# A change to a kernel

A Trainium2 kernel in Tile for eight cores. Each change is traced through the code before it is run; then its result is given, and at the end why.

## The inputs

From the reference program:

~~~python
kernel_name = 'mk_early_fusion_d1_tok_img1024_r4_64d3b9'
~~~

The reference program's inputs, by name, type and shape, before any split over the cores:

~~~text
x: bfloat16 [8, 512, 256, 4]
txt: bfloat16 [8, 77, 256]
L0_tok_weight: bfloat16 [256, 4]
L0_tok_weighted_sum: bfloat16 [256, 256]
L0_attn_in_proj_weight: bfloat16 [768, 256]
L0_attn_in_proj_bias: bfloat16 [768]
L0_attn_logit_scale: bfloat16 [16, 1, 1]
L0_attn_head_scale: bfloat16 [16, 1, 1]
L0_attn_out_w: bfloat16 [256, 256]
L0_attn_out_b: bfloat16 [256]
L0_ffn_gamma1: bfloat16 [256]
L0_ffn_Wq: bfloat16 [256, 256]
L0_ffn_bq: bfloat16 [256]
L0_ffn_Wdown: bfloat16 [256, 64]
L0_ffn_bdown: bfloat16 [64]
L0_ffn_Wup: bfloat16 [64, 512]
L0_ffn_bup: bfloat16 [512]
L0_ffn_Wo: bfloat16 [256, 256]
L0_ffn_bo: bfloat16 [256]
L0_ffn_gamma2: bfloat16 [256]
L0_ffn_Wg: bfloat16 [256, 8]
L0_ffn_bg: bfloat16 [8]
L0_ffn_We: bfloat16 [8, 256, 256]
~~~

## The kernel

This version passes the check below.

~~~python
import math
import numpy as np
import ml_dtypes
import concourse.bass as bass
import concourse.tile as tile
from concourse import mybir
F32 = mybir.dt.float32
BF16 = mybir.dt.bfloat16
AF = mybir.ActivationFunctionType
OP = mybir.AluOpType
AX = mybir.AxisListType
NEG = -1.0e30
NT = 5
SKEW = 3
GROUPS = [list(range(8))]
def input_shard_spec():
    return {"x": (None, ("core_a", "core_b", "hbm"), None, None)}
def _const_table():
    t = np.zeros((128, 128 + 128 + 64 + 256), np.float32)
    t[:, 0:128] = np.eye(128)
    t[:, 128:256] = 1.0
    p = np.arange(128)
    n4 = (p % 32) // 8
    par = (p % 32) // 16
    for c in range(4):
        t[:, 256 + c] = (n4 == c) * 1.0
        t[:, 272 + c] = np.where(n4 == c, 0.0, NEG)
    for c in range(2):
        t[:, 288 + c] = (par == c) * 1.0
        t[:, 304 + c] = np.where(par == c, 0.0, NEG)
    for c in range(2):
        for h in range(16):
            t[h, 320 + c * 128:320 + (c + 1) * 128] = (h == c * 8 + p // 16) * 1.0
    return t.astype(ml_dtypes.bfloat16)
def kernel(tc, ins, outs):
    nc = tc.nc
    out = outs[0]
    x = ins["x"]
    txt = ins["txt"]
    from contextlib import ExitStack
    with ExitStack() as st:
        cp = st.enter_context(tc.tile_pool(name="consts", bufs=1))
        wk = st.enter_context(tc.tile_pool(name="work", bufs=3))
        ev = st.enter_context(tc.tile_pool(name="evd", bufs=1, space=bass.MemoryType.DRAM))
        dp = st.enter_context(tc.tile_pool(name="dram", bufs=5, space=bass.MemoryType.DRAM))
        pt = st.enter_context(tc.tile_pool(name="ptr", bufs=2, space=bass.MemoryType.PSUM))
        pm = st.enter_context(tc.tile_pool(name="pmm", bufs=3, space=bass.MemoryType.PSUM))
        ps = st.enter_context(tc.tile_pool(name="psc", bufs=2, space=bass.MemoryType.PSUM))
        pa = st.enter_context(tc.tile_pool(name="pav", bufs=1, space=bass.MemoryType.PSUM))
        def ct(shape, dt, name):
            return cp.tile(shape, dt, name=name)
        def wt(shape, dt, name, bufs=None):
            return wk.tile(shape, dt, name=name, tag=name)
        def psum_t():
            return pt.tile([128, 1024], BF16, name="trp", tag="trp")
        def psum_m():
            return pm.tile([128, 512], F32, name="mmp", tag="mmp")
        nc.scalar.preload_act_table_set("natural_log_exp_and_others")
        pid = nc.sync.partition_id()
        cst = ct([128, 576], BF16, "cst")
        ctab = nc.inline_tensor(_const_table(), name="ctab")
        nc.sync.dma_start(cst[:], ctab[:])
        ident = cst[:, 0:128]
        ones = cst[:, 128:256]
        ht = [ct([128, 256], BF16, "htxt")]
        nc.gpsimd.memset(ht[0][:], 0.0)
        start = nc.s_assert_within(pid * 10 - (pid // 7) * 3, 0, 67)
        nc.sync.dma_start(ht[0][0:80, :], txt[:, bass.ds(start, 10), :].rearrange("b n f -> n b f"))
        def rows128(name):
            return ins[name][:, :].rearrange("(c p) f -> p c f", p=128)
        def rowload(eng, dst, src):
            eng.dma_start(dst, src.rearrange("(a f) -> a f", a=1))
        def colload(eng, dst, src):
            eng.dma_start(dst, src.rearrange("(c p) -> p c", p=128))
        win_raw = ct([128, 6, 256], BF16, "win_raw")
        ws_raw = ct([128, 2, 256], BF16, "ws_raw")
        tw_raw = ct([128, 2, 4], BF16, "tw_raw")
        wout_raw = ct([128, 2, 256], BF16, "wout_raw")
        w2 = ct([128, 2, 768], BF16, "w2")
        wdown_raw = ct([128, 2, 64], BF16, "wdown_raw")
        wup_raw = ct([65, 512], BF16, "wup_raw")
        wo = ct([128, 2, 256], BF16, "wo")
        wg = ct([128, 2, 8], BF16, "wg")
        we = ct([128, 8, 2, 256], BF16, "we")
        brow = ct([128, 1288], BF16, "brow")
        obrow = ct([128, 512], BF16, "obrow")
        bvc = ct([128, 2], BF16, "bvc")
        bdown = ct([65, 1], BF16, "bdown")
        gam_raw = ct([128, 4], BF16, "gam_raw")
        ls_raw = ct([1, 16], BF16, "ls_raw")
        hs_col = ct([16, 1], BF16, "hs_col")
        xs = []
        for tt in range(4):
            xs.append(ct([128, 1024], BF16, f"x{tt}"))
        def xload(tt):
            nc.sync.dma_start(xs[tt][:], x[:, tt * 16:(tt + 1) * 16, :, :].rearrange("b n i d -> n b (i d)"))
        nc.gpsimd.memset(brow[:], 0.0)
        nc.gpsimd.memset(obrow[:], 0.0)
        nc.gpsimd.memset(bdown[:], 1.0)
        nc.scalar.dma_start(win_raw[:], rows128("L0_attn_in_proj_weight"))
        nc.scalar.dma_start(ws_raw[:], rows128("L0_tok_weighted_sum"))
        nc.scalar.dma_start(tw_raw[:], rows128("L0_tok_weight"))
        xload(0)
        rowload(nc.gpsimd, brow[0:1, 0:512], ins["L0_attn_in_proj_bias"][0:512])
        nc.gpsimd.dma_start(ls_raw[:], ins["L0_attn_logit_scale"][:, :, :].rearrange("h a b -> (a b) h"))
        nc.gpsimd.dma_start(hs_col[:], ins["L0_attn_head_scale"][:, :, :].rearrange("h a b -> h (a b)"))
        nc.sync.dma_start(wout_raw[:], rows128("L0_attn_out_w"))
        xload(1)
        rowload(nc.gpsimd, obrow[0:1, 0:256], ins["L0_attn_out_b"][:])
        colload(nc.gpsimd, bvc[:], ins["L0_attn_in_proj_bias"][512:768])
        nc.sync.dma_start(w2[:, :, 0:256], rows128("L0_ffn_Wq"))
        nc.sync.dma_start(wdown_raw[:], rows128("L0_ffn_Wdown"))
        nc.sync.dma_start(wup_raw[0:64, :], ins["L0_ffn_Wup"][:, :])
        nc.gpsimd.dma_start(bdown[0:64, :], ins["L0_ffn_bdown"][:].rearrange("(p a) -> p a", a=1))
        rowload(nc.gpsimd, wup_raw[64:65, :], ins["L0_ffn_bup"][:])
        rowload(nc.gpsimd, brow[0:1, 512:768], ins["L0_ffn_bq"][:])
        colload(nc.gpsimd, gam_raw[:, 0:2], ins["L0_ffn_gamma1"][:])
        xload(2)
        nc.sync.dma_start(wo[:], rows128("L0_ffn_Wo"))
        xload(3)
        nc.sync.dma_start(wg[:], rows128("L0_ffn_Wg"))
        nc.sync.dma_start(we[:], ins["L0_ffn_We"][:, :, :].rearrange("e (c p) f -> p e c f", p=128))
        colload(nc.gpsimd, gam_raw[:, 2:4], ins["L0_ffn_gamma2"][:])
        rowload(nc.gpsimd, brow[0:1, 1280:1288], ins["L0_ffn_bg"][:])
        rowload(nc.gpsimd, obrow[0:1, 256:512], ins["L0_ffn_bo"][:])
        gam = ct([128, 4], F32, "gam")
        kc = ct([128, 4], F32, "kc")
        nc.vector.memset(kc[:, 0:1], 1e-5)
        nc.vector.memset(kc[:, 1:2], 1e-11)
        nc.vector.memset(kc[:, 2:3], 1e-6)
        LN17 = 0.5 * 17.0 * math.log(2.0)
        lsadd = ct([128, 32], F32, "lsadd")
        hsT = ct([128, 2], F32, "hsT")
        def prep_ls():
            hb = psum_m()
            nc.tensor.matmul(hb[:, 0:16], lhsT=ones[0:1, :], rhs=ls_raw[0:1, :], start=True, stop=True)
            nc.vector.tensor_scalar(lsadd[:, 0:16], hb[:, 0:16], math.log(1.0 / 0.01), LN17, OP.min, OP.add)
            nc.gpsimd.memset(lsadd[:, 16:32], LN17)
            hb = psum_m()
            for c in range(2):
                nc.tensor.matmul(hb[:, c:c + 1], lhsT=cst[0:16, 320 + c * 128:320 + (c + 1) * 128], rhs=hs_col[:],
                                 start=True, stop=True)
            nc.vector.tensor_copy(hsT[:], hb[:, 0:2])
        winT = ct([128, 2, 768], BF16, "winT")
        for kk in range(2):
            tp = psum_t()
            for r in range(6):
                nc.tensor.transpose(tp[:, r * 128:(r + 1) * 128], win_raw[:, r, kk * 128:(kk + 1) * 128], ident)
            if kk == 0:
                nc.scalar.copy(winT[:, kk, :], tp[:, 0:768])
            else:
                nc.vector.tensor_copy(winT[:, kk, :], tp[:, 0:768])
        wtok = ct([128, 2, 4, 256], BF16, "wtok")
        def prep_tok():
            tw = ct([128, 2, 4], F32, "tw")
            nc.vector.tensor_copy(tw[:], tw_raw[:])
            diag = ct([128, 2, 4, 128], BF16, "diag")
            for oc in range(2):
                for d in range(4):
                    nc.vector.tensor_scalar(diag[:, oc, d, :], ident, tw[:, oc, d:d + 1], None, OP.mult)
            for ih in range(2):
                for oc in range(2):
                    mp = psum_m()
                    nc.tensor.matmul(mp[:], lhsT=ws_raw[:, oc, ih * 128:(ih + 1) * 128],
                                     rhs=diag[:, oc].rearrange("p d o -> p (d o)"), start=True, stop=True)
                    dst = wtok[:, ih, :, oc * 128:(oc + 1) * 128]
                    src = mp[:].rearrange("p (d o) -> p d o", d=4)
                    if oc == 0:
                        nc.scalar.copy(dst, src)
                    else:
                        nc.vector.tensor_copy(dst, src)
        woutT = ct([128, 2, 256], BF16, "woutT")
        obb = ct([128, 256], F32, "obb")
        def prep_out():
            tp = psum_t()
            for kk in range(2):
                for r in range(2):
                    nc.tensor.transpose(tp[:, kk * 256 + r * 128:kk * 256 + (r + 1) * 128],
                                        wout_raw[:, r, kk * 128:(kk + 1) * 128], ident)
            for kk in range(2):
                nc.scalar.activation(woutT[:, kk, :], tp[:, kk * 256:(kk + 1) * 256], AF.Copy, scale=hsT[:, kk:kk + 1])
            mp = psum_m()
            for kk in range(2):
                nc.tensor.matmul(mp[:, 0:256], lhsT=bvc[:, kk:kk + 1].to_broadcast([128, 128]), rhs=woutT[:, kk, :],
                                 start=kk == 0, stop=False)
            nc.tensor.matmul(mp[:, 0:256], lhsT=ones, rhs=obrow[:, 0:256], start=False, stop=True)
            nc.scalar.copy(obb[:], mp[:, 0:256])
        wup = ct([65, 2, 16, 16], BF16, "wup")
        wup2 = wup[:].rearrange("p t h d -> p (t h d)")
        bob = ct([128, 256], F32, "bob")
        def prep_kv():
            nc.gpsimd.tensor_copy(wup[:], wup_raw[:].rearrange("p (h t d) -> p t h d", t=2, d=16))
            nc.gpsimd.tensor_copy(gam[:, 0:2], gam_raw[:, 0:2])
            tp = psum_t()
            wdT = ct([64, 256], BF16, "wdT")
            for kk in range(2):
                nc.tensor.transpose(tp[0:64, kk * 128:(kk + 1) * 128], wdown_raw[:, kk, :], ident)
            nc.scalar.copy(wdT[:], tp[0:64, 0:256])
            for kk in range(2):
                mp = psum_m()
                nc.tensor.matmul(mp[:], lhsT=wdT[:, kk * 128:(kk + 1) * 128], rhs=wup2[0:64, :], start=True, stop=True)
                nc.scalar.copy(w2[:, kk, 256:768], mp[:])
            mp = psum_m()
            nc.tensor.matmul(mp[0:1, :], lhsT=bdown[:], rhs=wup2, start=True, stop=True)
            nc.scalar.copy(brow[0:1, 768:1280], mp[0:1, :])
        def prep_bo():
            mp = psum_m()
            nc.tensor.matmul(mp[:, 0:256], lhsT=ones, rhs=obrow[:, 256:512], start=True, stop=True)
            nc.scalar.copy(bob[:], mp[:, 0:256])
            nc.gpsimd.tensor_copy(gam[:, 2:4], gam_raw[:, 2:4])
        NB = 3
        qkp1, qkp2, vp1, vb2 = [], [], [], []
        for b in range(NB):
            t1 = ct([128, 32, 32], BF16, f"qkp1_{b}")
            nc.gpsimd.tensor_copy(t1[:, 0:16, 16:32], cst[:, 256:272].unsqueeze(1).to_broadcast([128, 16, 16]))
            nc.gpsimd.tensor_copy(t1[:, 16:32, 16:32], cst[:, 272:288].unsqueeze(1).to_broadcast([128, 16, 16]))
            qkp1.append(t1)
            t2 = ct([128, 32, 32], BF16, f"qkp2_{b}")
            nc.gpsimd.tensor_copy(t2[:, 0:16, 16:32], cst[:, 288:304].unsqueeze(1).to_broadcast([128, 16, 16]))
            nc.gpsimd.tensor_copy(t2[:, 16:32, 16:32], cst[:, 304:320].unsqueeze(1).to_broadcast([128, 16, 16]))
            qkp2.append(t2)
            t3 = ct([128, 16, 18], BF16, f"vp1_{b}")
            nc.gpsimd.memset(t3[:], 1.0)
            vp1.append(t3)
            t4 = ct([128, 16, 18], BF16, f"vb2_{b}")
            nc.gpsimd.memset(t4[:], 1.0)
            vb2.append(t4)
        def transpose256(src, dst, scale=None):
            tp = psum_t()
            for kk in range(2):
                nc.tensor.transpose(tp[:, kk * 128:(kk + 1) * 128], src[:, kk * 128:(kk + 1) * 128], ident)
            if scale is None:
                nc.scalar.copy(dst[:].rearrange("p c t -> p (c t)"), tp[:, 0:256])
            else:
                for kk in range(2):
                    nc.scalar.activation(dst[:, kk, :], tp[:, kk * 128:(kk + 1) * 128], AF.Copy,
                                         scale=scale[:, kk:kk + 1])
        def softmax_av(S, Vt, scale, name):
            mx = wt([128, 16], F32, name + "mx")
            S3 = S[:].rearrange("p (a m) -> p a m", a=16)
            nc.vector.reduce_max(mx[:], S3, axis=AX.X)
            sm = wt([128, 16, 32], F32, name + "sm")
            nc.vector.tensor_tensor(sm[:], S3, mx[:].unsqueeze(2).to_broadcast([128, 16, 32]), OP.subtract)
            p = wt([128, 16, 32], BF16, name + "p")
            nc.scalar.activation(p[:], sm[:], AF.Exp, scale=scale)
            pT = wt([128, 16, 32], BF16, name + "pT")
            nc.vector.transpose(pT[:].rearrange("p a m -> p (a m)"), p[:].rearrange("p a m -> p (a m)"))
            av = pa.tile([128, 512], F32, name="avp", tag="avp")
            av3 = av[:, 0:16 * 20].rearrange("p (a d) -> p a d", d=20)
            for a in range(16):
                for j in range(4):
                    sl = slice(32 * j, 32 * j + 32)
                    nc.tensor.matmul(av3[sl, a, 0:17], lhsT=pT[sl, a, :], rhs=Vt[sl, a, 0:17],
                                     start=True, stop=True)
            rec = wt([128, 16], F32, name + "rec")
            nc.vector.reciprocal(rec[:], av3[:, :, 16])
            o = wt([128, 16, 16], BF16, name + "o")
            nc.vector.tensor_tensor(o[:], av3[:, :, 0:16], rec[:].unsqueeze(2).to_broadcast([128, 16, 16]), OP.mult)
            return o
        def proj(lhs, rhs, bias, mp, lo, n):
            o = mp[:, lo:lo + n]
            if bias is not None:
                nc.tensor.matmul(o, lhsT=ones, rhs=bias, start=True, stop=False)
            for kk in range(2):
                nc.tensor.matmul(o, lhsT=lhs[:, kk, :], rhs=rhs(kk), start=bias is None and kk == 0, stop=kk == 1)
        def rstd_act(dst, var, bias, scale):
            nc.scalar.activation(dst, var, AF.Ln, bias=bias, scale=scale)
            nc.scalar.activation(dst, dst, AF.Exp, scale=-0.5)
        def run(t):
            b = t % NB
            if t == 0:
                hsb_t = ht[0]
                h = wt([128, 256], F32, "h")
                nc.vector.tensor_copy(h[:], ht[0][:])
                hin = h
            else:
                xr = xs[t - 1][:].rearrange("p (i d) -> p d i", d=4)
                tp = psum_t()
                xT = wt([128, 8, 128], BF16, "xT")
                for ih in range(2):
                    for d in range(4):
                        c = ih * 4 + d
                        nc.tensor.transpose(tp[:, c * 128:(c + 1) * 128], xr[:, d, ih * 128:(ih + 1) * 128], ident)
                nc.scalar.copy(xT[:, 0:4, :].rearrange("p c t -> p (c t)"), tp[:, 0:512])
                nc.vector.tensor_copy(xT[:, 4:8, :].rearrange("p c t -> p (c t)"), tp[:, 512:1024])
                hp = psum_m()
                for c in range(8):
                    nc.tensor.matmul(hp[:, 0:256], lhsT=xT[:, c, :], rhs=wtok[:, c // 4, c % 4, :],
                                     start=c == 0, stop=c == 7)
                h = wt([128, 256], F32, "h")
                nc.scalar.copy(h[:], hp[:, 0:256])
            yield
            bs = wt([128, 6], F32, "bs1")
            nc.vector.bn_stats(bs[:], h[:])
            mv = wt([128, 2], F32, "mv1")
            nc.vector.bn_aggr(mv[:], bs[:])
            rs = wt([128, 1], F32, "rs1")
            rstd_act(rs[:], mv[:, 1:2], kc[:, 0:1], 1.0)
            xn = wt([128, 256], BF16, "xn1")
            nc.vector.tensor_scalar(xn[:], h[:], mv[:, 0:1], rs[:], OP.subtract, OP.mult)
            xnT = wt([128, 2, 128], BF16, "xnT1")
            transpose256(xn, xnT)
            yield
            qk = psum_m()
            proj(xnT, lambda kk: winT[:, kk, 0:512], brow[:, 0:512], qk, 0, 512)
            vv = psum_m()
            proj(xnT, lambda kk: winT[:, kk, 512:768], None, vv, 0, 256)
            nc.scalar.copy(vp1[b][:, :, 0:16], vv[:, 0:256].rearrange("p (h d) -> p h d", d=16))
            yield
            sq = wt([128, 32, 16], F32, "sq")
            nc.scalar.activation(sq[:].rearrange("p h d -> p (h d)"), qk[:], AF.Square)
            ssq = wt([128, 32], F32, "ssq")
            nc.vector.reduce_sum(ssq[:], sq[:], axis=AX.X)
            nc.vector.tensor_scalar(ssq[:], ssq[:], 1e-24, None, OP.max)
            lnq = wt([128, 32], F32, "lnq")
            nc.scalar.activation(lnq[:], ssq[:], AF.Ln, scale=float(2 ** 17))
            nc.vector.scalar_tensor_tensor(lnq[:], lnq[:], -0.5, lsadd[:], OP.mult, OP.add)
            rn = wt([128, 32], F32, "rn")
            nc.scalar.activation(rn[:], lnq[:], AF.Exp)
            nc.vector.tensor_tensor(qkp1[b][:, :, 0:16], qk[:].rearrange("p (h d) -> p h d", d=16),
                                    rn[:].unsqueeze(2).to_broadcast([128, 32, 16]), OP.mult)
            qkT = wt([128, 32, 32], BF16, "qkT1")
            nc.vector.transpose(qkT[:].rearrange("p h t -> p (h t)"), qkp1[b][:].rearrange("p h c -> p (h c)"))
            yield
            S = ps.tile([128, 512], F32, name="sp", tag="sp")
            for hh in range(16):
                for j in range(4):
                    sl = slice(32 * j, 32 * j + 32)
                    nc.tensor.matmul(S[sl, hh * 32:(hh + 1) * 32], lhsT=qkT[sl, hh, :], rhs=qkT[sl, 16 + hh, :],
                                     start=True, stop=True)
            yield
            o1 = softmax_av(S, vp1[b], 1.0, "a1")
            yield
            hob = wt([128, 256], F32, "hob")
            nc.gpsimd.tensor_tensor(hob[:], h[:], obb[:], OP.add)
            oT = wt([128, 2, 128], BF16, "oT1")
            transpose256(o1[:].rearrange("p h d -> p (h d)"), oT)
            ap = psum_m()
            proj(oT, lambda kk: woutT[:, kk, :], None, ap, 0, 256)
            h2 = wt([128, 256], F32, "h2")
            nc.vector.tensor_tensor(h2[:], ap[:, 0:256], hob[:], OP.add)
            yield
            bs2 = wt([128, 6], F32, "bs2")
            nc.vector.bn_stats(bs2[:], h2[:])
            mv2 = wt([128, 2], F32, "mv2")
            nc.vector.bn_aggr(mv2[:], bs2[:])
            r2 = wt([128, 2], F32, "r2")
            nc.scalar.activation(r2[:, 0:1], mv2[:, 1:2], AF.Ln, bias=kc[:, 0:1])
            nc.scalar.activation(r2[:, 1:2], mv2[:, 1:2], AF.Ln, bias=kc[:, 1:2], scale=1.0 + 1e-6)
            nc.scalar.activation(r2[:], r2[:], AF.Exp, scale=-0.5)
            xf = wt([128, 256], F32, "xf")
            nc.gpsimd.tensor_scalar(xf[:], h2[:], mv2[:, 0:1], r2[:, 0:1], OP.subtract, OP.mult)
            nc.gpsimd.tensor_tensor(xf[:], xf[:], bob[:], OP.add)
            h1 = wt([128, 256], BF16, "h1")
            nc.vector.tensor_scalar(h1[:], h2[:], mv2[:, 0:1], r2[:, 1:2], OP.subtract, OP.mult)
            yield
            h1T = wt([128, 2, 128], BF16, "h1T")
            transpose256(h1, h1T, gam[:, 0:2])
            qk2 = psum_m()
            proj(h1T, lambda kk: w2[:, kk, 0:512], brow[:, 512:1024], qk2, 0, 512)
            v2 = psum_m()
            proj(h1T, lambda kk: w2[:, kk, 512:768], brow[:, 1024:1280], v2, 0, 256)
            nc.scalar.copy(qkp2[b][:, :, 0:16], qk2[:].rearrange("p (h d) -> p h d", d=16))
            v2s = wt([128, 256], BF16, "v2s")
            nc.scalar.copy(v2s[:], v2[:, 0:256])
            vd = dp.tile([16, 8, 256], BF16, name="vd", tag="vd")
            nc.sync.dma_start(vd[:].rearrange("i q f -> q i f"), v2s[:])
            nc.sync.dma_start(vb2[b][:, :, 0:16], vd[:].rearrange("i q (g d) -> (q g) i d", d=16))
            yield
            qkT2 = wt([128, 2, 16, 2, 16], BF16, "qkT2")
            for s_ in range(2):
                nc.vector.transpose(qkT2[:, s_].rearrange("p i t h -> p h t i"),
                                    qkp2[b][:, s_ * 16:(s_ + 1) * 16, :])
            S2 = ps.tile([128, 512], F32, name="sp", tag="sp")
            for i in range(16):
                for j in range(4):
                    sl = slice(32 * j, 32 * j + 32)
                    nc.tensor.matmul(S2[sl, i * 32:(i + 1) * 32], lhsT=qkT2[sl, 0, i].rearrange("p t h -> p (t h)"),
                                     rhs=qkT2[sl, 1, i].rearrange("p t h -> p (t h)"), start=True, stop=True)
            yield
            o2 = softmax_av(S2, vb2[b], 0.25, "a2")
            yield
            o2r = wt([128, 256], BF16, "o2r")
            od = dp.tile([16, 8, 256], BF16, name="od", tag="od")
            nc.sync.dma_start(od[:].rearrange("i q (g d) -> (q g) i d", d=16), o2[:])
            nc.sync.dma_start(o2r[:], od[:].rearrange("i q f -> q i f"))
            yield
            o2T = wt([128, 2, 128], BF16, "o2T")
            transpose256(o2r, o2T)
            wp = psum_m()
            proj(o2T, lambda kk: wo[:, kk, :], None, wp, 0, 256)
            x2 = wt([128, 256], F32, "x2")
            nc.vector.tensor_tensor(x2[:], wp[:, 0:256], xf[:], OP.add)
            yield
            sq2 = wt([128, 256], F32, "sq2")
            ss2 = wt([128, 1], F32, "ss2")
            nc.scalar.activation(sq2[:], x2[:], AF.Square, accum_out=ss2[:])
            r3 = wt([128, 1], F32, "r3")
            rstd_act(r3[:], ss2[:], kc[:, 2:3], 1.0 / 256.0)
            h3 = wt([128, 256], BF16, "h3")
            nc.vector.tensor_scalar(h3[:], x2[:], r3[:], None, OP.mult)
            yield
            h3T = wt([128, 2, 128], BF16, "h3T")
            transpose256(h3, h3T, gam[:, 2:4])
            gp = psum_m()
            proj(h3T, lambda kk: wg[:, kk, :], brow[:, 1280:1288], gp, 0, 8)
            gm = wt([128, 1], F32, "gm")
            nc.vector.reduce_max(gm[:], gp[:, 0:8], axis=AX.X, negate=True)
            ge = wt([128, 8], F32, "ge")
            gs = wt([128, 1], F32, "gs")
            nc.scalar.activation(ge[:], gp[:, 0:8], AF.Exp, bias=gm[:], accum_out=gs[:])
            gr = wt([128, 1], F32, "gr")
            nc.vector.reciprocal(gr[:], gs[:])
            gt = wt([128, 8], BF16, "gt")
            nc.vector.tensor_scalar(gt[:], ge[:], gr[:], None, OP.mult)
            yield
            gb = wt([128, 8, 128], BF16, "gb")
            for half in range(2):
                gbp = psum_m()
                for e4 in range(4):
                    e = half * 4 + e4
                    nc.tensor.matmul(gbp[:, e4 * 128:(e4 + 1) * 128], lhsT=gt[:, e:e + 1].to_broadcast([128, 128]),
                                     rhs=ident, start=True, stop=True)
                nc.scalar.copy(gb[:, half * 4:half * 4 + 4, :].rearrange("p e t -> p (e t)"), gbp[:])
            hg = wt([128, 2, 8, 128], BF16, "hg")
            for kk in range(2):
                eng = (nc.vector, nc.gpsimd)[kk]
                eng.tensor_tensor(hg[:, kk], gb[:], h3T[:, kk:kk + 1, :].to_broadcast([128, 8, 128]), OP.mult)
            base = wt([128, 256], F32, "base")
            nc.gpsimd.tensor_tensor(base[:], h2[:], x2[:], OP.add)
            yield
            mo = psum_m()
            for kk in range(2):
                for e in range(8):
                    nc.tensor.matmul(mo[:, 0:256], lhsT=hg[:, kk, e, :], rhs=we[:, e, kk, :],
                                     start=e == 0 and kk == 0, stop=e == 7 and kk == 1)
            res = wt([128, 256], BF16, "res")
            nc.vector.tensor_tensor(res[:], mo[:, 0:256], base[:], OP.add)
            yield
            np_ = 16 if t > 0 else 10
            every = ev.tile([8, 8, np_, 256], BF16, name=f"every{t}")
            with tc.collective(replica_groups=GROUPS, shared_outs=[every[:]], sems=1) as cc:
                (recv,) = cc.sems
                inc = cc.remote_dma_broadcast_einops(every[:], res[0:np_ * 8, :], remote_sem=recv,
                                                     repeat="R (n b) f -> S b R n f", sizes={"b": 8})
                cc.wait_inc(recv, inc, acquire=[every[:]])
            if t > 0:
                o4 = out[:, 0:512, :].rearrange("b (r m) f -> b r m f", r=8)[:, :, (t - 1) * 16:t * 16, :]
                nc.sync.dma_start(o4.rearrange("b r m f -> b r (m f)"), every[:].rearrange("b r n f -> b r (n f)"))
            else:
                o4 = out[:, 512:582, :].rearrange("b (r m) f -> b r (m f)", r=7)
                nc.sync.dma_start(o4, every[:, 0:7].rearrange("b r n f -> b r (n f)"))
                nc.sync.dma_start(out[:, 582:589, :], every[:, 7, 3:10, :])
        gens = [run(t) for t in range(NT)]
        preps = {(0, 0): [prep_ls], (0, 2): [prep_tok], (0, 5): [prep_out], (0, 7): [prep_kv, prep_bo]}
        NS = 18
        order = sorted([(s_ + SKEW * t, t, s_) for t in range(NT) for s_ in range(NS)])
        for _, t, s_ in order:
            for f in preps.get((t, s_), []):
                f()
            next(gens[t], None)
~~~

## The check

Each version is built for the chip and then run in the instruction-level simulator with its race detector on. The run must end, and the outputs must be finite and agree with the reference within bounds. A version can fail by a data race, a semaphore race, a deadlock, NaN or inf, wrong values, a read of memory that it has not written, or a refusal by the build. The simulator fills memory that was never written with NaN and refuses most reads of bytes that still belong to an earlier tile. Tile gives a tile its slot at its first write; tiles of one tag take their slots in the order in which the code first writes them, while other ready work may be reordered; a deadlock over slots is found when the kernel is built. The race detector takes semaphore waits and drains, with what follows from them, as order. Queue order serves between TensorE's matmuls and transposes, except in the row-tile case below; on another engine it does not order a compute instruction's write after an earlier compute instruction's read, whatever the distance. It also counts as data races, when nothing orders them, two engines on one PSUM bank and 32-partition quadrant, reads included; two matmuls from different row tiles of one tiling mode into one bank and quadrant; and two Pool instructions in which different Q7 cores both read or both write the same 16 partitions, the cores being counted from each operand's start partition. A wait on an engine's compute instruction covers its earlier compute instructions. Most reads of SBUF or PSUM bytes last written under another tensor's name are refused, padding included.

## Change 1, to the kernel above

~~~diff
--- before.py
+++ after.py
@@ -11,7 +11,9 @@
 AX = mybir.AxisListType
 NEG = -1.0e30
 NT = 5
-SKEW = 3
+SKEW = 1
+TAGS = {"a1sm": "sm", "a2sm": "sm", "a1p": "p", "a2p": "p", "a1pT": "pT", "a2pT": "pT", "qkT1": "qkT", "qkT2": "qkT"}
+BUFS = {"sm": 3, "p": 3, "pT": 4, "qkT": 4, "hg": 2, "gb": 3, "xT": 3, "sq": 3, "sq2": 2}
 GROUPS = [list(range(8))]
 def input_shard_spec():
     return {"x": (None, ("core_a", "core_b", "hbm"), None, None)}
@@ -50,7 +52,8 @@
         def ct(shape, dt, name):
             return cp.tile(shape, dt, name=name)
         def wt(shape, dt, name, bufs=None):
-            return wk.tile(shape, dt, name=name, tag=name)
+            tag = TAGS.get(name, name)
+            return wk.tile(shape, dt, name=name, tag=tag, bufs=BUFS.get(tag, 5))
         def psum_t():
             return pt.tile([128, 1024], BF16, name="trp", tag="trp")
         def psum_m():
@@ -208,7 +211,7 @@
             nc.tensor.matmul(mp[:, 0:256], lhsT=ones, rhs=obrow[:, 256:512], start=True, stop=True)
             nc.scalar.copy(bob[:], mp[:, 0:256])
             nc.gpsimd.tensor_copy(gam[:, 2:4], gam_raw[:, 2:4])
-        NB = 3
+        NB = 5
         qkp1, qkp2, vp1, vb2 = [], [], [], []
         for b in range(NB):
             t1 = ct([128, 32, 32], BF16, f"qkp1_{b}")
@@ -452,7 +455,7 @@
                 nc.sync.dma_start(o4, every[:, 0:7].rearrange("b r n f -> b r (n f)"))
                 nc.sync.dma_start(out[:, 582:589, :], every[:, 7, 3:10, :])
         gens = [run(t) for t in range(NT)]
-        preps = {(0, 0): [prep_ls], (0, 2): [prep_tok], (0, 5): [prep_out], (0, 7): [prep_kv, prep_bo]}
+        preps = {(0, 0): [prep_ls], (0, 1): [prep_tok], (0, 5): [prep_out], (0, 7): [prep_kv, prep_bo]}
         NS = 18
         order = sorted([(s_ + SKEW * t, t, s_) for t in range(NT) for s_ in range(NS)])
         for _, t, s_ in order:
~~~

### Trace

1. The hunks, in order.
 - `SKEW = 3` becomes 1. `TAGS` merges a1/a2 `sm`, `p`, `pT` and qkT1/qkT2 into four tags. `BUFS` sets counts per tag.
 - `wt` passes `tag` and `bufs=BUFS.get(tag, 5)`; before, every tag had the pool's 3.
 - `NB = 5`: five sets of `qkp1`, `qkp2`, `vp1`, `vb2`.
 - `prep_tok` moves from (0,2) to (0,1).

2. Schedule. `order` sorts `s_ + SKEW * t`, then t. At time T, track t runs segment T−t, older tracks first. T=0: track 0 seg 0. T=1: track 0 seg 1, track 1 seg 0. T=8: track 0 seg 8 down to track 4 seg 4. T=21: track 4 seg 17 alone. Every segment still runs once, in order within its track.

3. Do the preps still precede their readers? `wtok` is first read in track 1 seg 0 at (1,1,0). `prep_tok` is called before (1,0,1), which sorts earlier, so the move is what the smaller skew needs. `lsadd` and `hsT` come at T=0, read from T=3 and T=5. `woutT` and `obb` come before (5,0,5); track 0 seg 6 reads them at T=6. `prep_kv` and `prep_bo` run before (7,0,7); `bob` is read there, `w2` and `gam` at T=8. Gate columns `gam[:, 2:4]` are read at T=14. All are written first.

4. Merged tags, shape and content. qkT1 is [128,32,32] BF16 and qkT2 [128,2,16,2,16] BF16: 2048 B each. `sm` is 2048 B, `p` and `pT` 1024 B, the same in both softmaxes. Could a read meet the old name's bytes? qkT1 is filled by one 32-block transpose over 1024 columns; qkT2 by two over `qkT2[:, s_]`, 512 each; `sm`, `p`, `pT` by whole-tile writes. None is left partial.

5. Slots, four-buffer tags. qkT writes: qkT1(0..4) at T=3..7, qkT2(0..4) at T=9..13. qkT1(4) needs qkT1(0)'s slot, whose last reader is the S matmuls at T=4. qkT2(0) is the sixth and needs qkT1(1), read at T=5. pT: a1 at T=5..9, a2 at T=10..14, each read in its own segment. Every freeing reader stands earlier in code.

6. Small tags. `sm`, `p`, `sq`, `xT`, `gb`, `sq2` are written and finished inside one segment. `hg` has two: hg(t) is written in seg 15 and read in seg 16. At T=16 track 0 reads hg(0) before track 1 writes hg(1); hg(2) at T=17 follows that reader. The default tags have five buffers for five tracks, so long-lived `h`, `h2`, `xf`, `x2`, `base`, `res` never reuse a slot.

7. PSUM: 2+3+2+1 = 8 banks, unchanged. `sp` has two: S(4) is written at T=8 after S(3)'s reader. S2(0) is written at T=9 while S(4) is unread, taking the slot S(3) freed. S2(1) at T=10 follows S(4)'s read at T=9. `avp` has one and is consumed in its segment.
 `mmp`: qk(t) lives from seg 2 to seg 3. At T=7, before qk(4)'s readers, track 0's preps and track 1's `ap` are allocated. Could they starve? qk(4) holds one slot, two circulate. Even if one insisted on that slot, qk(4)'s readers need only `sq`, `ssq`, `lsadd`, `lnq`, `rn`, `qkp1[4]`, none of which waits on those products, and ready work may be taken first.

8. Space. Constants: about 46,448 B outside the sets, plus 5×(2048+2048+576+576) = 26,240, giving 72,688. Work: default tags sum to 13,856 B, times 5 = 69,280; listed tags: xT 6144, sq 6144, qkT 8192, sm 6144, p 3072, pT 4096, sq2 2048, gb 6144, hg 8192 = 50,176. Total 192,144 B. The Trainium skill's SBUF page leaves about 208 KiB, 212,992 B, so 20 KiB remain.

9. `NB = 5`: the loop fills constant columns and ones for all five sets; b = t, so nothing is rewritten by a later track.

10. Races. Reused slots cross engines (DVE to PE for `qkT` and `pT`, ACT to DVE for `p`), and Tile generates those waits. The score matmuls still use row tile j with column quadrant j. Each `every{t}` is its own DRAM tile; `vd`/`od` have five. Collectives remain in t order on every core, and `res` is no longer reused.

11. Weighing: no fault found. The riskiest access is qkT2 in qkT1's slots, closed by the S matmuls at T=4..7 preceding it and full overwrites. That `tile` accepts `bufs` is not printed. Forecast: it should pass.

Verdict before the run: it passes the check (chance of passing: 88 in 100).

### Result

The version passed the check.

## Why change 1 passed

A near version read memory that it had not written, or went out of bounds:

~~~text
concourse.bass_interp.WorkerFailure: Worker process crashed during simulation: 1 (exit code 1), 2 (exit code 1), 3 (exit code 1), 4 (exit code 1), 5 (exit code 1), 6 (exit code 1), 7 (exit code 1), 8 (exit code 1)
Worker 1 raised RuntimeError: Attempt to read data for sbuf tensor wtok_221 (id: 34) accessed memory that's uninitialized
(The other workers' errors are in this exception's `raised`, and on stderr.)
~~~

From that version to this one:

~~~diff
--- before.py
+++ after.py
@@ -456,5 +456,5 @@
                 nc.sync.dma_start(out[:, 582:589, :], every[:, 7, 3:10, :])
         gens = [run(t) for t in range(NT)]
-        preps = {(0, 0): [prep_ls], (0, 2): [prep_tok], (0, 5): [prep_out], (0, 7): [prep_kv, prep_bo]}
+        preps = {(0, 0): [prep_ls], (0, 1): [prep_tok], (0, 5): [prep_out], (0, 7): [prep_kv, prep_bo]}
         NS = 18
         order = sorted([(s_ + SKEW * t, t, s_) for t in range(NT) for s_ in range(NS)])
~~~

The place that could most easily have broken is the first read of `wtok`. With `SKEW = 1`, `order` gives track 1's segment 0 the key (1, 1, 0), and that segment's matmuls read `rhs=wtok[:, c // 4, c % 4, :]`. In the version that passed, `prep_tok` hangs on (0, 1), whose key is (1, 0, 1). It sorts first, so the copies into `wtok` are traced before the matmuls.

The near version keeps `(0, 2): [prep_tok]`, key (2, 0, 2), which comes after (1, 1, 0). Its run stopped with "sbuf tensor wtok_221 ... accessed memory that's uninitialized". Tile orders accesses as the code traces them, so a read traced before the write gets no dependency on it. That rule follows from the code and the message together. With the old `SKEW = 3` the read stood at (3, 1, 0), after (2, 0, 2), which is what protected the old entry.

The shared slots are sound as well: the `qkT` tag has four buffers, and each reader that frees a slot is traced before the write that reuses it. One transpose fills the whole of qkT1, and two together fill the whole of qkT2.

On a chip. No chip run of this version is shown, and a pass in the simulator leaves that open.

The trace in hindsight. The forecast was right. Step 3 decided it: it compared (1,0,1) with (1,1,0) and found the moved entry necessary, which the near run confirms.

Step 6 holds: counted by the `yield` lines, `gb` is written and read in segment 15, and `hg` is written in segment 15 and read in segment 16 by the `mo` matmuls, as the step says.

Step 11 is false in one range. The `S` matmuls that free the slots taken by the qkT2 tiles stand at T=5..8, not T=4..7: qkT2(3), the ninth write of the tag, needs the slot of qkT1(4), which is read at T=8. That is still before its write at T=12, so the conclusion stands.

Step 11's doubt about `bufs` in `tile` rested on an unprinted signature; the pass settles it. Step 7's doubt about `mmp` slots is settled too: the build found no deadlock.

To carry over. When a change shortens the skew of interleaved generators, recompute the sort key of every one-time preparation against the first segment that reads its tile, since a read traced before the write gets no dependency.
